# Graph attention layer with top-two mixture-of-experts feed-forward network

A Trainium2 kernel in raw Bass, and a series of changes to it. Each change is traced through the code, then its result is given.

The attention phase walks 128 tiles in 32 groups of four as a software pipeline: `pair_blocks` calls `step(g, q)` on VectorE, ScalarE and TensorE, and each step works on several groups at different stages. Scores, probabilities and outputs pass through PSUM buffers `S`, `PT`, `OD` and `ON`, while the projections, transposes and router logits take turns in the single bank `M0`. Named semaphores count finished groups or tiles, and `m0_free` walks `M0_ORDER` backwards to find the semaphore that says the previous user of `M0` has been read. GpSimd normalises, builds masks and scatters rows, and the sync queue moves data to and from DRAM. Later phases route tokens, run the shared and routed experts and combine the results with the residual.

## The inputs

The reference program's inputs, by name, type and shape:

~~~text
x: float32 [128, 128, 128]
adj: float32 [128, 128, 128]
L0_gnn_Wq: float32 [128, 128]
L0_gnn_bq: float32 [128]
L0_gnn_Wk: float32 [128, 128]
L0_gnn_bk: float32 [128]
L0_gnn_Wv: float32 [128, 128]
L0_gnn_bv: float32 [128]
L0_gnn_Wo: float32 [128, 128]
L0_gnn_bo: float32 [128]
L0_ffn_Wr: float32 [128, 8]
L0_ffn_W1s: float32 [128, 512]
L0_ffn_b1s: float32 [512]
L0_ffn_W2s: float32 [512, 128]
L0_ffn_b2s: float32 [128]
L0_ffn_W1p: float32 [8, 128, 512]
L0_ffn_b1p: float32 [8, 512]
L0_ffn_W2p: float32 [8, 512, 128]
L0_ffn_b2p: float32 [8, 128]
~~~

## The kernel

This version passes the check below. Parts that the changes do not touch are left out, as marked.

~~~python
from contextlib import ExitStack
import concourse.bass as bass
from concourse import mybir
ALU = mybir.AluOpType
ACT = mybir.ActivationFunctionType
AX_X = mybir.AxisListType.X
F32 = mybir.dt.float32
U32 = mybir.dt.uint32
I32 = mybir.dt.int32
F16 = mybir.dt.float16
BF16 = mybir.dt.bfloat16
P = 128
NT = 128
GT = 4
NG = NT // GT
H = 8
HD = 16
VW = 2 * HD
HH = H // 2
NEG = -9000000000000000.0
EPS = 1e-5
E = 8
EA = E + 1
FC = 4
F = FC * P
TOP = 2
SHARED = E
UT = GT * P
WHOLE = TOP * NT * P // UT - E
HALF = UT // 2
NU = WHOLE + (TOP * NT * P - WHOLE * UT) // HALF + E
ROW = P + 2
REGION = NT * P + UT
assert REGION % P == 0 and (E - 1) * REGION // P + NT <= 2048
BLANK = E * REGION
SENT = NG - 5
KEPT = SENT + 2
SCALE_COLS = (NT + 1) * E
XS = 64.0
WS = 64.0
HS = 16.0
def attention_phase(nc, ctx, d, x_res, x_rows, row_words, logits, rt, row_sent, xT_dram, slots_dram):
    def sb(name, shape, dt=F32):
        return ctx.enter_context(nc.sbuf_tensor(name, shape, dt))
    def ps(name, shape, dt=F32):
        return ctx.enter_context(nc.psum_tensor(name, shape, dt))
    def sem(name):
        return ctx.enter_context(nc.semaphore(name))
# ... lines 49 to 71 left out
    QT = sb("QT", [P, 2, GT * P])
    KT = sb("KT", [P, 2, 2, GT * P])
    V = sb("V", [P, 2, GT, H, VW])
# ... lines 75 to 94 left out
    S = ps("S", [P, 4, 512])
    PT = ps("PT", [P, HH, P])
    OD = ps("OD", [P, 512])
    ON = ps("ON", [P, 512])
    M0 = ps("M0", [P, 512])
    S_heads = S[:, :, 0:2 * P].rearrange("p r (e k) -> p r e k", e=2)
    RANK = ON[:, H * VW:H * VW + GT * E].rearrange("p (j e) -> p j e", e=E)
    ON_heads = ON[:, 0:H * VW].rearrange("p (h c) -> p h c", h=H)
    consts = sem("consts")
    prep = sem("prep")
    bias_ps = sem("bias_ps")
    x_loaded = [sem("x_loaded0"), sem("x_loaded1")]
    adj_loaded = [sem("adj_loaded0"), sem("adj_loaded1")]
    names = ["bn1_done", "aggr1", "xn_ready", "mask_ready", "bias_added", "xT_ps", "xT_sb", "q_ps", "q_sb",
             "k_ps", "k_sb", "k_even", "v_ps", "v_sb", "aT_ps", "aT_sb", "out_ps", "x2_done", "bn2_done", "aggr2", "rs1_done", "rs2_done", "ve1_done", "ve2_done", "rows_kept", "xc1_done", "xc2_done",
             "xs2_done", "hi_done", "split_done", "x2T_in", "lg_ps", "lg_sb",
             "top_done", "eq_done", "keyed", "key_done", "pick_done", "rest_done", "rank_ps", "counted", "slot_terms", "slot_ready",
             "s_ps", "max_done", "sub_done", "exp_done", "pt_ps", "pt_sb", "pv_ps", "o_sb", "on_ps", "rec_done", "norm_done"]
    s = {n: sem(n) for n in names}
    def wait(eng, name, count):
        if not (isinstance(count, int) and count <= 0):
            eng.wait_ge(s[name], count)
    def set_up(eng, g):
        if not isinstance(g, int):
            eng.wait_ge(prep, 4)
    def has(g, off=0, n=NG):
        return not isinstance(g, int) or 0 <= g - off < n
    M0_ORDER = [("aT", 2, "aT_sb"), ("out", 2, "x2_done"), ("xT", -1, "xT_sb"),
                ("Q", -1, "q_sb"), ("K", -1, "k_sb"), ("V", -1, "v_sb"), ("lg", 3, "lg_sb")]
    def m0_free(pe, task, g):
        at = [t[0] for t in M0_ORDER].index(task)
        while True:
            at -= 1
            if at < 0:
                at, g = len(M0_ORDER) - 1, g - 1
                if isinstance(g, int) and g < -1:
                    return
            _, off, emptied = M0_ORDER[at]
            if has(g, off):
                wait(pe, emptied, g - off + 1)
                return
# ... lines 136 to 138 left out
    NCONST = 13
# ... lines 140 to 143 left out
    def _(sp):
# ... lines 145 to 152 left out
        def load_x(g, q):
            if not isinstance(g, int) or g >= 2:
                sp.wait_ge(x_loaded[q], g // 2 * 16 if isinstance(g, int) else (g - q) * 8)
            sp.dma_start(x_res[:, bass.ds(g * GT, GT), :],
                         d["x"][bass.ds(g * GT, GT)].rearrange("b t c -> t b c")).then_inc(x_loaded[q], 16)
        def load_adj(g, q):
            wait(sp, "mask_ready", g - 1)
            sp.dma_start(adj[:, q], d["adj"][bass.ds(g * GT, GT)].rearrange("b t c -> t b c")).then_inc(adj_loaded[q], 16)
        def store_xT(g, q):
            wait(sp, "x2T_in", (g + 1) * GT * 16)
            sp.dma_start(xT_dram[bass.ds(g, 1)].rearrange("o p a t -> p o a t"),
                         xT[:, q].unsqueeze(1)).then_inc(xT_stored[q], 16)
        def keep_rows(g):
            wait(sp, "split_done", g + 1)
            sp.dma_start(x_rows[:, bass.ds(g * GT, GT), 0:2 * P], x16[:].rearrange("p j a c -> p j (a c)"))\
                .then_inc(s["rows_kept"], 16)
        def turn_rows(g, q):
            for j in range(GT):
# ... lines 171 to 202 left out
        for g in range(NG - 6, NG):
            store_xT(g, g % 2)
            if g + 1 < NG:
                keep_rows(g + 1)
                turn_rows(g + 1, (g + 1) % 2)
        sp.wait_ge(s["rows_kept"], 16 * NG)
        sp.wait_ge(xT_stored[0], 16 * NG // 2)
        sp.wait_ge(xT_stored[1], 16 * NG // 2)
    def pair_blocks(eng, step):
        step(-1, 1)
        step(0, 0)
        step(1, 1)
        step(2, 0)
        step(3, 1)
        with eng.Fori(2, NG // 2 - 1) as r:
            step(2 * r, 0)
            step(2 * r + 1, 1)
        step(NG - 2, 0)
        step(NG - 1, 1)
        step(NG, 0)
        step(NG + 1, 1)
        step(NG + 2, 0)
    @nc_block.gpsimd
    def _(pool):
# ... lines 227 to 233 left out
        def norm1(g, q):
            wait(pool, "aggr1", g + 1)
            wait(pool, "xT_ps", g)
            pool.tensor_scalar(ve1[:], mv1[:, q, :, 1], EPS, None, ALU.add).then_inc(s["ve1_done"], 1)
            wait(pool, "ve1_done", g + 1)
            pool.tensor_tensor(rs1[:, q], ve1[:], half[:], ALU.pow).then_inc(s["rs1_done"], 1)
            xg = x_res[:, bass.ds(g * GT, GT), :]
            pool.wait_ge(s["rs1_done"], 1)
            pool.tensor_tensor(xn[:], xg, mv1[:, q, :, 0:1].to_broadcast([P, GT, P]),
                               ALU.subtract).then_inc(s["xc1_done"], 1)
            wait(pool, "rs1_done", g + 1)
            wait(pool, "xc1_done", g + 1)
            pool.tensor_tensor(xn[:], xn[:], rs1[:, q].unsqueeze(2).to_broadcast([P, GT, P]),
                               ALU.mult).then_inc(s["xn_ready"], 1)
# ... lines 248 to 253 left out
        def split(g):
            wait(pool, "aggr2", g + 1)
            wait(pool, "split_done", g)
            pool.tensor_scalar(ve2[:], mv2[:, :, 1], EPS, 1.0 / (XS * XS), ALU.add, ALU.mult).then_inc(s["ve2_done"], 1)
            wait(pool, "ve2_done", g + 1)
            pool.tensor_tensor(rs2s[:], ve2[:], half[:], ALU.pow).then_inc(s["rs2_done"], 1)
            pool.tensor_tensor(xc2[:], x_res[:, bass.ds(g * GT, GT), :], mv2[:, :, 0:1].to_broadcast([P, GT, P]),
                               ALU.subtract).then_inc(s["xc2_done"], 1)
            wait(pool, "rs2_done", g + 1)
            wait(pool, "xc2_done", g + 1)
            pool.tensor_tensor(xc2[:], xc2[:], rs2s[:].unsqueeze(2).to_broadcast([P, GT, P]),
                               ALU.mult).then_inc(s["xs2_done"], 1)
# ... lines 266 to 268 left out
            if g >= 2:
                pool.wait_ge(xT_stored[g % 2], g // 2 * 16)
            wait(pool, "rows_kept", 16 * g)
            wait(pool, "xs2_done", g + 1)
            pool.tensor_copy(x16[:, :, 0], xc2[:]).then_inc(s["hi_done"], 1)
            wait(pool, "hi_done", g + 1)
            pool.tensor_tensor(x16[:, :, 1], xc2[:], x16[:, :, 0], ALU.subtract).then_inc(s["split_done"], 1)
        def mask(g, q):
            pool.wait_ge(adj_loaded[q], (g // 2 + 1) * 16)
            wait(pool, "s_ps", (g - 1) * GT)
            pool.tensor_scalar(negmask[:, q], adj[:, q], 0.0, NEG, ALU.is_le, ALU.mult).then_inc(s["mask_ready"], 1)
        def scatter(g, j, paced=None):
            if paced is not None and paced < NT:
                wait(pool, "s_ps", paced + 1)
            wait(pool, "slot_ready", g + 1)
            wait(pool, "rows_kept", 16 * (g + 1))
            if g:
                pool.wait_ge(row_sent[j], 16 * g)
            pool.indirect_dma_start(slots_dram, bass.IndirectOffsetOnAxis(ap=rt.pair_slot[:, g * GT + j, 0:1], axis=0),
                                    row_words[:, g * GT + j, :], None).then_inc(row_sent[j], 16)
        mask(0, 0)
        norm1(0, 0)
# ... lines 291 to 310 left out
    def _(dve):
        dve.wait_ge(consts, 16 * NCONST)
        dve.wait_ge(prep, 4)
        dve.tensor_scalar(wr64[:], wr[:], WS, None, ALU.mult).then_inc(prep, 1)
        dve.tensor_scalar(bv_mat[:], ones[:], cols[:, 2:3], None, ALU.mult).then_inc(prep, 1)
        dve.tensor_scalar(qb[:], cols[:, 0:1], 0.25, None, ALU.mult).then_inc(prep, 1)
        dve.tensor_scalar(kb[:], parity[:], cols[:, 1:2], None, ALU.mult).then_inc(prep, 1)
        dve.wait_ge(prep, 8)
        dve.tensor_copy(wr16[:, 0], wr64[:]).then_inc(prep, 1)
        dve.wait_ge(prep, 9)
        dve.tensor_tensor(wr16[:, 1], wr64[:], wr16[:, 0], ALU.subtract).then_inc(prep, 1)
        dve.wait_ge(ids_set, 1)
        dve.tensor_scalar(phase, distance, E - 1, None, ALU.bitwise_and).then_inc(scan_steps, 1)
        dve.wait_ge(scan_steps, 1)
        dve.tensor_scalar(rt.later[:], phase, 0.0, None, ALU.is_equal).then_inc(scan_steps, 1)
        dve.wait_ge(scan_steps, 2)
        dve.scalar_tensor_tensor(out=rt.later[:], in0=distance, scalar=float(E), in1=rt.later[:],
                                 op0=ALU.is_ge, op1=ALU.mult).then_inc(scan_steps, 1)
        dve.tensor_copy(rt.before[:], xc2[:, 0]).then_inc(scan_steps, 1)
        dve.memset(rt.ones[:], 1.0).then_inc(scan_steps, 1)
        dve.tensor_scalar(rt.base[:], rt.keys[:], -float(REGION), float(E * REGION), ALU.mult, ALU.add).then_inc(scan_steps, 1)
        dve.wait_ge(scan_steps, 6)
        dve.tensor_scalar(count[:, 0], rt.base[:], 1.0 / P, None, ALU.mult).then_inc(s["counted"], 1)
        dve.wait_ge(bias_ps, 1)
        dve.tensor_tensor(out_bias[:], M0[:, 0:P], bo_rows[:], ALU.add).then_inc(prep, 1)
        def stats1(g, q):
            set_up(dve, g)
            dve.wait_ge(x_loaded[q], (g // 2 + 1) * 16 if isinstance(g, int) else (g - q) * 8 + 16)
            wait(dve, "xn_ready", g - 1)
            wait(dve, "aggr1", g)
            for j in range(GT):
                last = dve.bn_stats(bn1[:, j, :], x_res[:, g * GT + j, :])
            last.then_inc(s["bn1_done"], 1)
        def gather1(g, q):
            wait(dve, "bn1_done", g + 1)
            if not isinstance(g, int):
                dve.memset(turn[:], 0.0)
            for j in range(GT):
                last = dve.bn_aggr(mv1[:, q, j, :], bn1[:, j, :])
            last.then_inc(s["aggr1"], 1)
        def keep_K(g, q):
            wait(dve, "k_ps", g + 1)
            dve.tensor_scalar(KT[:, q, 0], M0[:, :], parity[:, 0:1], kb[:, 0:1], ALU.mult, ALU.add).then_inc(s["k_even"], 1)
        def residual(g):
            wait(dve, "out_ps", g + 1)
            wait(dve, "bias_added", g + 1)
            xg = x_res[:, bass.ds(g * GT, GT), :]
            dve.tensor_tensor(xg, M0[:, :].rearrange("p (j c) -> p j c", j=GT), xg, ALU.add).then_inc(s["x2_done"], 1)
        def stats2(g):
            set_up(dve, g)
            wait(dve, "x2_done", g + 1)
            wait(dve, "aggr2", g)
            for j in range(GT):
                last = dve.bn_stats(bn2[:, j, :], x_res[:, g * GT + j, :])
            last.then_inc(s["bn2_done"], 1)
        def gather2(g):
            set_up(dve, g)
            wait(dve, "bn2_done", g + 1)
            wait(dve, "xs2_done", g)
            for j in range(GT):
                last = dve.bn_aggr(mv2[:, j, :], bn2[:, j, :])
            last.then_inc(s["aggr2"], 1)
        def normalise(t, g, q, j):
            wait(dve, "on_ps", t + 1)
            wait(dve, "norm_done", t)
            dve.reciprocal(rden[:], ON_heads[:, :, HD]).then_inc(s["rec_done"], 1)
            wait(dve, "rec_done", t + 1)
            if j == 0:
                wait(dve, "aT_ps", g - 1)
            dve.tensor_tensor(attn[:, q, j], ON_heads[:, :, 0:HD], rden[:].unsqueeze(2).to_broadcast([P, H, HD]),
                              ALU.mult).then_inc(s["norm_done"], 1)
        def softmax_shift(t, b):
            wait(dve, "s_ps", t + 1)
            wait(dve, "sub_done", t)
            dve.tensor_reduce(smax[:].rearrange("p (r e) -> p r e", e=2), S_heads, AX_X, ALU.max).then_inc(s["max_done"], 1)
            wait(dve, "max_done", t + 1)
            wait(dve, "pt_ps", 2 * (t - 1))
            dve.tensor_tensor(probs[:, b].rearrange("p (r e) k -> p r e k", e=2), S_heads,
                              smax[:].rearrange("p (r e) -> p r e", e=2).unsqueeze(3).to_broadcast([P, 4, 2, P]),
                              ALU.subtract).then_inc(s["sub_done"], 1)
        def choose(g, q):
            set_up(dve, g)
            lg = logits[:, bass.ds(g * GT, GT), :]
            top = rt.top1[:, bass.ds(g * GT, GT)]
            keys = rt.keys[:].unsqueeze(1).to_broadcast([P, GT, E])
            wait(dve, "lg_sb", g + 1)
            dve.tensor_reduce(top, lg, AX_X, ALU.max).then_inc(s["top_done"], 1)
            set_up(dve, g)
            wait(dve, "top_done", g + 1)
            dve.tensor_tensor(eq[:], lg, top.unsqueeze(2).to_broadcast([P, GT, E]), ALU.is_equal).then_inc(s["eq_done"], 1)
            wait(dve, "eq_done", g + 1)
            dve.tensor_tensor(eq[:], eq[:], keys, ALU.mult).then_inc(s["keyed"], 1)
        def pick_first(g, q):
            set_up(dve, g)
            lg = logits[:, bass.ds(g * GT, GT), :]
            keys = rt.keys[:].unsqueeze(1).to_broadcast([P, GT, E])
            wait(dve, "keyed", g + 1)
            dve.tensor_reduce(key[:], eq[:], AX_X, ALU.max).then_inc(s["key_done"], 1)
            wait(dve, "key_done", g + 1)
            dve.tensor_tensor(pick[:, q, 0:GT], key[:].unsqueeze(2).to_broadcast([P, GT, E]), keys,
                              ALU.is_equal).then_inc(s["pick_done"], 1)
            set_up(dve, g)
            wait(dve, "pick_done", g + 1)
            dve.scalar_tensor_tensor(out=lg, in0=pick[:, q, 0:GT], scalar=-3.0e38, in1=lg,
                                     op0=ALU.mult, op1=ALU.add).then_inc(s["rest_done"], 1)
        def place(g, q, turned):
            wait(dve, "rank_ps", g + 1)
            wait(dve, "on_ps", turned)
            dve.tensor_tensor(eq[:], RANK, pick[:, q, 0:GT], ALU.mult).then_inc(s["slot_terms"], 1)
            with nc.allow_low_precision(reason="whole numbers up to 2048"):
                dve.tensor_reduce(count[:, 1 - q], pick[:, q].rearrange("p j e -> p e j"), AX_X, ALU.add).then_inc(s["counted"], 1)
            set_up(dve, g)
            wait(dve, "slot_terms", g + 1)
            with nc.allow_low_precision(reason="whole numbers below 2 ** 24"):
                dve.tensor_reduce(rt.pair_slot[:, bass.ds(g * GT, GT), 0], eq[:], AX_X, ALU.add).then_inc(s["slot_ready"], 1)
        def step(g, q):
            if isinstance(g, int) and g == -1:
                stats1(0, 0)
                gather1(0, 0)
                stats1(1, 1)
                gather1(1, 1)
                keep_K(0, 0)
                return
            for j in range(GT):
                t = g * GT + j
                if j == 0 and has(g, -2):
                    stats1(g + 2, q)
                if j == 2 and has(g, 2):
                    stats2(g - 2)
                if j == 3 and has(g, -1):
                    keep_K(g + 1, 1 - q)
                if has(t, 0, NT):
                    softmax_shift(t, j % 2)
                if j == 1 and has(g, 2):
                    residual(g - 2)
                if j == 3 and has(g, 2):
                    gather2(g - 2)
                if j == 3 and has(g, 4):
                    place(g - 4, q, min(t - 2, NT) if isinstance(t, int) else t - 2)
                if has(t, 3, NT):
                    normalise(t - 3, g if j == 3 else g - 1, q if j == 3 else 1 - q, (j - 3) % GT)
                if j == 1 and has(g, 4):
                    choose(g - 4, q)
                if j == 2 and has(g, 4):
                    pick_first(g - 4, q)
                if j == 0 and has(g, -2):
                    gather1(g + 2, q)
        pair_blocks(dve, step)
        choose(NG - 1, (NG - 1) % 2)
        pick_first(NG - 1, (NG - 1) % 2)
        place(NG - 1, (NG - 1) % 2, NT)
    @nc_block.scalar
    def _(act):
        act.wait_ge(prep, 8)
        def evac(task, g, q):
            if task == "xT":
                wait(act, "xT_ps", g + 1)
                act.activation(xnT[:], M0[:, :], ACT.Copy).then_inc(s["xT_sb"], 1)
            elif task == "Q":
                wait(act, "q_ps", g + 1)
                act.activation(QT[:, q], M0[:, :], ACT.Identity, bias=qb[:], scale=0.25).then_inc(s["q_sb"], 1)
            elif task == "K":
                wait(act, "k_ps", g + 1)
                wait(act, "k_even", g + 1)
                act.activation(KT[:, q, 1], M0[:, :], ACT.Identity, bias=kb[:, 1:2],
                               scale=parity[:, 1:2]).then_inc(s["k_sb"], 1)
            elif task == "V":
                wait(act, "v_ps", g + 1)
                act.activation(V[:, q, :, :, 0:HD].rearrange("p j h c -> p (j h) c"),
                               M0[:, :].rearrange("p (j c) -> p j c", c=HD), ACT.Copy).then_inc(s["v_sb"], 1)
            elif task == "aT":
                wait(act, "aT_ps", g + 1)
                act.activation(attnT[:], M0[:, :], ACT.Copy).then_inc(s["aT_sb"], 1)
            elif task == "lg":
                set_up(act, g)
                wait(act, "lg_ps", g + 1)
                act.activation(logits[:, bass.ds(g * GT, GT), :], M0[:, 0:GT * E].rearrange("p (j e) -> p j e", e=E),
                               ACT.Copy, scale=1.0 / (XS * WS)).then_inc(s["lg_sb"], 1)
        def keep_transposed(t, half):
            wait(act, "pt_ps", 2 * t + half + 1)
            if half == 0:
                wait(act, "pv_ps", t - 1)
            return PT[:, :, :]
        def step(g, q):
            for j in range(GT):
                t = g * GT + j
                b = {0: ("lg", g - 4, q), 1: None, 2: ("xT", g + 1, 1 - q), 3: ("K", g + 1, 1 - q)}[j]
                a = {0: ("aT", g - 2, q), 1: None, 2: ("Q", g + 1, 1 - q), 3: ("V", g + 1, 1 - q)}[j]
                if b and has(b[1]):
                    evac(*b)
                if has(t, 1, NT):
                    act.activation(pT[:, (j - 1) % 2, 0:HH], keep_transposed(t - 1, 0), ACT.Copy).then_inc(s["pt_sb"], 1)
                if a and has(a[1]):
                    evac(*a)
                if has(t, 1, NT):
                    act.activation(pT[:, (j - 1) % 2, HH:H], keep_transposed(t - 1, 1), ACT.Copy).then_inc(s["pt_sb"], 1)
                if has(t, 0, NT):
                    wait(act, "sub_done", t + 1)
                    pr = probs[:, j % 2]
                    act.activation(pr, pr, ACT.Exp).then_inc(s["exp_done"], 1)
                if has(t, 2, NT):
                    wait(act, "pv_ps", t - 1)
                    act.activation(oT[:], OD[:, 0:2 * P].rearrange("p (a t) -> p a t", a=2), ACT.Copy).then_inc(s["o_sb"], 1)
        pair_blocks(act, step)
        evac("lg", NG - 1, (NG - 1) % 2)
    @nc_block.tensor
    def _(pe):
        pe.wait_ge(prep, 8)
        pe.matmul(M0[:, 0:P], bv_mat[:], wo[:], start=True, stop=True).then_inc(bias_ps, 1)
        pe.wait_ge(prep, 11)
        def m0_task(task, g, q, step_g):
            if task == "xT":
                wait(pe, "xn_ready", g + 1)
                m0_free(pe, task, step_g)
                for j in range(GT):
                    mm = pe.transpose(M0[:, j * P:(j + 1) * P], xn[:, j], ident[:])
                mm.then_inc(s["xT_ps"], 1)
            elif task in "QK":
                m0_free(pe, task, step_g)
                mm = pe.matmul(M0[:, :], (wq if task == "Q" else wk)[:], xnT[:], start=True, stop=True)
                mm.then_inc(s["q_ps" if task == "Q" else "k_ps"], 1)
            elif task == "V":
                m0_free(pe, task, step_g)
                wait(pe, "k_even", g + 1)
                for j in range(GT):
                    mm = pe.matmul(M0[:, j * P:(j + 1) * P], xnT[:, j * P:(j + 1) * P], wv[:], start=True, stop=True)
                mm.then_inc(s["v_ps"], 1)
            elif task == "aT":
                wait(pe, "norm_done", (g + 1) * GT)
                m0_free(pe, task, step_g)
                for j in range(GT):
                    mm = pe.transpose(M0[:, j * P:(j + 1) * P], attn[:, q, j].rearrange("p h c -> p (h c)"), ident[:])
                mm.then_inc(s["aT_ps"], 1)
            elif task == "out":
                wait(pe, "aT_sb", g + 1)
                m0_free(pe, task, step_g)
                for j in range(GT):
                    mm = pe.matmul(M0[:, j * P:(j + 1) * P], attnT[:, j * P:(j + 1) * P], wo[:], start=True, stop=True)
                mm.then_inc(s["out_ps"], 1)
            elif task == "lg":
                wait(pe, "x2T_in", (g + 1) * GT * 16)
# ... lines 552 to 557 left out
        def rank(g, q, tiles):
            wait(pe, "pick_done", g + 1)
            wait(pe, "counted", g + 1)
            wait(pe, "norm_done", tiles)
            pe.matmul(RANK, rt.before[:], pick[:, q, 0:GT], start=True, stop=False)
            pe.matmul(RANK, rt.ones[:], pick[:, q, GT].unsqueeze(1).to_broadcast([P, GT, E]), start=False, stop=False)
            for j in range(GT - 1):
                mm = pe.matmul(RANK[:, j + 1:GT], rt.ones[:], pick[:, q, j].unsqueeze(1).to_broadcast([P, GT - 1 - j, E]),
                               start=False, stop=j == GT - 2)
            mm.then_inc(s["rank_ps"], 1)
        def step(g, q):
            for j in range(GT):
                t = g * GT + j
                tasks = {0: (None, ("aT", g - 2, q), None), 1: (None, ("out", g - 2, q), None),
                         2: (("xT", g + 1, 1 - q), ("Q", g + 1, 1 - q), ("K", g + 1, 1 - q)),
                         3: (None, ("V", g + 1, 1 - q), ("lg", g - 3, 1 - q))}[j]
                if has(t, 0, NT):
                    if j == 0:
                        wait(pe, "k_sb", g + 1)
                        wait(pe, "k_even", g + 1)
                        wait(pe, "mask_ready", g + 1)
                    wait(pe, "sub_done", t)
                    for r in range(4):
                        rows = slice(32 * r, 32 * r + 32)
                        pe.matmul(S_heads[:, r], QT[rows, q, j * P:(j + 1) * P], KT[rows, q, :, j * P:(j + 1) * P],
                                  start=True, stop=False)
                    for r in range(4):
                        mm = pe.matmul(S_heads[:, r], identb[:], negmask[:, q, j].unsqueeze(1).to_broadcast([P, 2, P]),
                                       start=False, stop=True)
                    mm.then_inc(s["s_ps"], 1)
                if j == 3 and has(g, 4):
                    rank(g - 4, q, min(t - 3, NT) if isinstance(t, int) else t - 3)
                if tasks[0] and has(tasks[0][1]):
                    m0_task(*tasks[0], g)
                if has(t, 1, NT):
# ... lines 593 to 610 left out
                if has(t, 2, NT):
                    vq, vj = (q, j - 2) if j >= 2 else (1 - q, j + 2)
                    if vj == 0:
                        wait(pe, "v_sb", g + 1)
                    wait(pe, "pt_sb", 2 * (t - 1))
                    wait(pe, "o_sb", t - 2)
                    for a in range(2):
                        for r in range(HH):
                            mm = pe.matmul(OD[VW * r:VW * r + VW, a * P:(a + 1) * P], V[:, vq, vj, HH * a + r],
                                           pT[:, j % 2, HH * a + r], start=True, stop=True)
                    mm.then_inc(s["pv_ps"], 1)
                if tasks[2] and has(tasks[2][1]):
                    m0_task(*tasks[2], g)
        pair_blocks(pe, step)
        rank(NG - 1, (NG - 1) % 2, NT)
def router_phase(nc, ctx, d, f, rt, logits, row_words, row_sent, xT_dram, slots_dram):
    def sb(name, shape, dt=F32):
        return ctx.enter_context(nc.sbuf_tensor(name, shape, dt))
    def sem(name):
        return ctx.enter_context(nc.semaphore(name))
    CH = 8
    CT = NT // CH
    eq = f.h16[:, 0, 0].rearrange("p c t -> p (c t)").bitcast(F32).rearrange("p (t e) -> p t e", e=E)
    pick2 = f.h16[:, 0, 1, 0:2].rearrange("p c t -> p (c t)").rearrange("p (t e) -> p t e", e=E)
# ... lines 635 to 637 left out
    NB = EA * FC + EA
    bias_rows = sb("bias_rows", [NB, P])
    R = f.Y[:, :].rearrange("p b j c -> p b (j c)")
# ... lines 641 to 654 left out
    def _(sp):
        sp.dma_start(f.hid[:, 0], d["W1s"]).then_inc(w_loaded[0], 16)
        sp.dma_start(f.hid[:, 1].rearrange("p (c d) -> p c d", c=FC),
                     d["W2s"].rearrange("(c p) d -> p c d", p=P)).then_inc(w_loaded[1], 16)
        sp.dma_start(f.ident[:], d["ident"]).then_inc(c_loaded, 16)
        sp.dma_start(bias_rows[0:E * FC], d["b1p"].rearrange("e (c p) -> (e c) p", p=P)).then_inc(c_loaded, 16)
        sp.dma_start(bias_rows[E * FC:EA * FC], d["b1s"].rearrange("(c p) -> c p", p=P)).then_inc(c_loaded, 16)
        sp.dma_start(bias_rows[EA * FC:EA * FC + E], d["b2p"]).then_inc(c_loaded, 16)
        sp.dma_start(bias_rows[EA * FC + E:NB], d["b2s"].unsqueeze(0)).then_inc(c_loaded, 16)
        for u in range(2):
            sp.dma_start(f.xT[:, u].unsqueeze(1), xT_dram[u:u + 1].rearrange("o p a t -> p o a t"))\
                .then_inc(f.xT_ready[u], 16)
    @block.scalar
    def _(act):
        for n, parts in enumerate(shared_parts):
            st = f.hid[:, n]
            act.wait_ge(w_loaded[n], 16)
            act.activation(st, st, ACT.Copy, scale=WS).then_inc(w_scaled, 1)
            act.wait_ge(w_scaled, n + 1)
            act.activation(parts[0], st, ACT.Copy).then_inc(w_hi, 1)
        act.wait_ge(biases_ps, 1)
        act.activation(f.biases[:], f.B6[:, 0:NB], ACT.Copy).then_inc(biases_sb, 1)
        act.wait_ge(diff_ready, 1)
        act.activation(rt.e2[:], diff[:], ACT.Exp).then_inc(exp2_ready, 1)
        act.wait_ge(exp2_ready, 1)
    @block.gpsimd
    def _(pool):
        for g in range(SENT, KEPT):
            if g == KEPT - 1:
                for n, parts in enumerate(shared_parts):
                    pool.wait_ge(w_hi, n + 1)
                    pool.tensor_tensor(parts[1], f.hid[:, n], parts[0], ALU.subtract).then_inc(w_lo, 1)
            for j in range(GT):
                pool.wait_ge(row_sent[j], 16 * g)
                pool.indirect_dma_start(slots_dram, bass.IndirectOffsetOnAxis(ap=rt.pair_slot[:, g * GT + j, 0:1], axis=0),
                                        row_words[:, g * GT + j, :], None).then_inc(row_sent[j], 16)
        for j in range(GT):
            pool.wait_ge(row_sent[j], 16 * KEPT)
        pool.tensor_copy(row_words[:, 0:KEPT * GT, P:P + 1], row_words[:, 0:KEPT * GT, P + 1:P + 2]).then_inc(second_ids, 1)
        pool.wait_ge(second_ids, 1)
        pool.wait_ge(w_lo, 2)
# ... lines 696 to 722 left out
    def _(dve):
        steps = [0]
        def then(ins):
            steps[0] += 1
            ins.then_inc(routed, 1)
            dve.wait_ge(routed, steps[0])
        def wide(v):
            return v.unsqueeze(2).to_broadcast([P, NT, E])
        def over_tiles(v):
            return v.unsqueeze(1).to_broadcast([P, NT, E])
        keys = over_tiles(rt.keys[:])
        then(dve.tensor_reduce(m2[:], logits[:], AX_X, ALU.max))
        dve.tensor_tensor(diff[:], m2[:], rt.top1[:], ALU.subtract).then_inc(diff_ready, 1)
        then(dve.tensor_tensor(eq, logits[:], wide(m2[:]), ALU.is_equal))
        then(dve.tensor_tensor(eq, eq, keys, ALU.mult))
        then(dve.tensor_reduce(key[:], eq, AX_X, ALU.max))
        dve.tensor_tensor(pick2, wide(key[:]), keys, ALU.is_equal).then_inc(pick2_ready, 1)
        dve.wait_ge(counts_ps, 1)
        dve.tensor_copy(counts, chunk_counts.unsqueeze(2).to_broadcast([P, CH, P])).then_inc(counts_sb, 1)
        dve.wait_ge(ranks_ps, 1)
        then(dve.tensor_tensor(eq, R_tiles, pick2, ALU.mult))
        with nc.allow_low_precision(reason="whole numbers below 2 ** 24"):
            then(dve.tensor_reduce(rt.pair_slot[:, :, 1], eq, AX_X, ALU.add))
        then(dve.tensor_copy(rt.tot[:], totals))
class Ffn:
    def __init__(self, nc, ctx, logits):
        def ps(name, shape, dt=F32):
            return ctx.enter_context(nc.psum_tensor(name, shape, dt))
        def sb(name, shape, dt=F32):
            return ctx.enter_context(nc.sbuf_tensor(name, shape, dt))
# ... lines 753 to 769 left out
    def semaphores(self, nc, ctx, kind):
        def sem(name):
            return ctx.enter_context(nc.semaphore(f"{name}_{kind}"))
# ... lines 773 to 811 left out
    def activate(self, act, u, e, b, w=UT):
        def hi(c):
            act.wait_ge(self.gelu_done, u * FC + c + 1)
            if c == 0 and not (isinstance(u, int) and u < 2):
                act.wait_ge(self.y_ps, u - 1)
            act.activation(self.h16[:, b, 0, c, 0:w], self.hid[:, c, 0:w], ACT.Copy, scale=HS).then_inc(self.hi_done, 1)
        for c in range(FC):
            act.wait_ge(self.z_ps, u * FC + c + 1)
# ... lines 820 to 825 left out
            act.activation(self.hid[:, c, 0:w], self.Z[:, c, 0:w], ACT.Gelu, bias=self.b1[:, e, c:c + 1],
                           scale=1.0 / (XS * WS)).then_inc(self.gelu_done, 1)
        hi(FC - 1)
    def lows(self, dve, u, b, w=UT):
# ... lines 830 to 833 left out
def shared_phase(nc, ctx, d, f, rt, x_res, pair_weight, x_rows, row_words, row_sent, xT_dram, slots_dram):
    def sb(name, shape, dt=F32):
        return ctx.enter_context(nc.sbuf_tensor(name, shape, dt))
    def sem(name):
        return ctx.enter_context(nc.semaphore(name))
    NW = TOP * E
    NS = 4
# ... lines 841 to 844 left out
    FREED = 7
    STAGE = 12
# ... lines 847 to 868 left out
    U = NG
# ... lines 870 to 876 left out
    def _(sp):
        sp.dma_start(unit_ids[:], d["unit-ids"].unsqueeze(0)).then_inc(c_loaded, 16)
        sp.dma_start(blank[:, P:P + 1], d["no_pair"]).then_inc(c_loaded, 16)
        def stage_weight(n):
# ... lines 881 to 884 left out
        def blank_rows(at):
            sp.dma_start(slots_dram[bass.ds(at, UT), :].rearrange("(p j) c -> p j c", p=P),
                         blank[:].unsqueeze(1).to_broadcast([P, GT, ROW])).then_inc(blanked, 16)
        staged = 0
        for u in range(2, U):
# ... lines 890 to 906 left out
    def _(pool):
# ... lines 908 to 910 left out
        def scatter(t, k):
            j = t % GT
            pool.wait_ge(row_sent[j], 16 * (k * NG + t // GT))
            pool.indirect_dma_start(slots_dram, bass.IndirectOffsetOnAxis(ap=rt.pair_slot[:, t, k:k + 1], axis=0),
                                    row_words[:, t, :], None).then_inc(row_sent[j], 16)
        firsts = NG - KEPT
        seconds = 0
# ... lines 918 to 936 left out
    def _(pe):
        def unit(u, b):
            pe.wait_ge(f.xT_ready[b], u * 8 + 16 if b == 0 else u * 8 + 8)
            f.hidden(pe, u, SHARED, b)
            if not (isinstance(u, int) and u < 1):
                f.output(pe, u - 1, SHARED, 1 - b)
            if not (isinstance(u, int) and u < 2):
                f.back(pe, u - 2, b)
        unit(0, 0)
        unit(1, 1)
        unit(2, 0)
        unit(3, 1)
        with pe.Fori(2, U // 2) as r:
            unit(2 * r, 0)
            unit(2 * r + 1, 1)
        f.back(pe, U - 2, 0)
        f.output(pe, U - 1, SHARED, 1)
        f.back(pe, U - 1, 1)
    @block.scalar
    def _(act):
        def unit(u, b):
            f.activate(act, u, SHARED, b)
        unit(0, 0)
        unit(1, 1)
        with act.Fori(1, U // 2) as r:
            unit(2 * r, 0)
            unit(2 * r + 1, 1)
    @block.vector
    def _(dve):
# ... lines 966 to 1024 left out
        def split_weight(n):
            hi, lo = w_parts(n)
            dve.wait_ge(w_staged[n % NS], 16 * (n // NS + 1))
            dve.tensor_scalar(hi, stage[:, n % NS], WS, None, ALU.mult).then_inc(w_hi, 1)
            dve.wait_ge(w_hi, n + 1)
            dve.scalar_tensor_tensor(out=lo, in0=stage[:, n % NS], scalar=WS, in1=hi,
# ... lines 1031 to 1051 left out
def routed_phase(nc, ctx, d, f, x_rows, unit_expert, unit_start, slots_dram, pairs_dram):
    def sem(name):
        return ctx.enter_context(nc.semaphore(name))
    f.semaphores(nc, ctx, "r")
    spare = x_rows[:, :, :].rearrange("p t c -> p (t c)")
    NY = 2
    NIN = 8
    LEAD = 6
# ... lines 1060 to 1070 left out
    U = NU
# ... lines 1072 to 1087 left out
    def _(sp):
        def load(u, n, w, w1, w2):
            if not early(u, LEAD):
                sp.wait_ge(f.back_read, u + 1 - LEAD)
            row = sp.value_load(unit_start[0:1, bass.ds(u, 1)], min_val=0, max_val=BLANK)
            sp.dma_start_transpose(f.xT[:, n, :, 0:w], slot_halves[bass.ds(row, w), 0:2 * P]).then_inc(turned[n], 16)
            sp.dma_start(pair_of[n][:, 0:w // P].unsqueeze(2), slots_dram[bass.ds(row, w), P:P + 1].rearrange("(j p) o -> p j o", p=P),
                         allow_slow_non_contiguous=True)\
                .then_inc(numbers_in[n], 16)
        octets(sp, load)
    @block.gpsimd
    def _(pool):
        def send(u, n, w, w1, w2):
            pool.wait_ge(f.back_read, u + 1)
            pool.wait_ge(numbers_in[n], turns(u, n, NIN) + 16)
            f.take_wait(pool, u)
            for j in range(w // P):
                pool.indirect_dma_start(
                    pairs_dram,
                    bass.IndirectOffsetOnAxis(ap=pair_of[n][:, j:j + 1], axis=0),
                    y_sb[n % NY][:, j], None,
                    bounds_check=TOP * NT * P - 1, oob_is_err=False).then_inc(sent[n % NY], 16)
        octets(pool, send)
        for n in range(NY):
            pool.wait_ge(sent[n], 16 * (WHOLE * GT + (NU - WHOLE) * HALF // P) // NY)
    @block.tensor
    def _(pe):
        def expert(u):
            return pe.value_load(unit_expert[0:1, bass.ds(u, 1)], min_val=0, max_val=E - 1)
        def unit(u, n, w, w1, w2):
            pe.wait_ge(turned[n], turns(u, n, NIN) + 16)
            f.hidden(pe, u, expert(u), n, w)
            if not early(u, 1):
                f.output(pe, u - 1, expert(u - 1), 1 - n % 2, w1)
            if not early(u, 2):
                f.back(pe, u - 2, n % 2, w2)
        octets(pe, unit)
        f.back(pe, U - 2, 0, HALF)
        f.output(pe, U - 1, expert(U - 1), 1, HALF)
        f.back(pe, U - 1, 1, HALF)
    @block.scalar
    def _(act):
        def unit(u, n, w, w1, w2):
            e = act.value_load(unit_expert[0:1, bass.ds(u, 1)], min_val=0, max_val=E - 1)
            f.activate(act, u, e, n % 2, w)
        octets(act, unit)
    @block.vector
    def _(dve):
        def sends_before(u, n, w):
            if w == UT:
                return turns(u, n, NY) * GT
            return turns(WHOLE, 0, NY) * GT + (turns(u, n, NY) - turns(WHOLE, 0, NY)) * (HALF // P)
        def keep_y(u, n, w):
            dve.wait_ge(f.back_ps, u + 1)
            if not early(u, NY):
                dve.wait_ge(sent[n], sends_before(u, n, w))
            dve.tensor_copy(y_sb[n][:, 0:w // P], f.B7[:, 0:w].rearrange("p (j c) -> p j c", c=P)).then_inc(f.back_read, 1)
        def keep_yT(u, b, w):
            e = dve.value_load(unit_expert[0:1, bass.ds(u, 1)], min_val=0, max_val=E - 1)
            f.keep_yT(dve, u, bass.ds(e, 1), b, w)
        def unit(u, n, w, w1, w2):
            f.lows(dve, u, n % 2, w)
            if not early(u, 1):
                keep_yT(u - 1, 1 - n % 2, w1)
            if not early(u, 2):
                keep_y(u - 2, n % NY, w2)
        octets(dve, unit)
        keep_y(U - 2, 0, HALF)
        keep_yT(U - 1, 1, HALF)
        keep_y(U - 1, 1, HALF)
def combine_phase(nc, ctx, x_res, pair_weight, pairs_dram, out):
    def sem(name):
        return ctx.enter_context(nc.semaphore(name))
    CT = 8
    NB = 3
    y = ctx.enter_context(nc.sbuf_tensor("y_pairs", [P, NB, TOP, CT, P], F32))
# ... lines 1164 to 1169 left out
    def _(sp):
        for i in range(steps):
            if i >= NB:
                sp.wait_ge(both_added, i - NB + 1)
            for k in range(TOP):
                sp.dma_start(y[:, i % NB, k], pairs[:, k, i * CT:(i + 1) * CT, :]).then_inc(loaded[i % NB], 16)
    @block.scalar
    def _(act):
        for i in range(steps):
            act.wait_ge(both_added, i + 1)
            act.dma_start(out[i * CT:(i + 1) * CT].rearrange("b t c -> t b c"),
                          x_res[:, i * CT:(i + 1) * CT, :]).then_inc(stored, 16)
        act.wait_ge(stored, 16 * steps)
    @block.vector
    def _(dve):
        for i in range(steps):
            dve.wait_ge(loaded[i % NB], 16 * TOP * (i // NB + 1))
            for k in range(TOP):
                if k:
                    dve.wait_ge(first_added, i + 1)
                for t in range(CT):
                    xt = x_res[:, i * CT + t, :]
                    ins = dve.scalar_tensor_tensor(out=xt, in0=y[:, i % NB, k, t],
                                                   scalar=pair_weight[:, i * CT + t, k:k + 1], in1=xt,
                                                   op0=ALU.mult, op1=ALU.add)
                ins.then_inc(both_added if k else first_added, 1)
class Routing:
    def __init__(self, nc, ctx):
        def sb(name, shape, dt=F32):
            return ctx.enter_context(nc.sbuf_tensor(name, shape, dt))
# ... lines 1200 to 1211 left out
def build(nc, d, out):
    xT_dram = nc.dram_tensor("xT_dram", (NG, P, 2, UT), F16).ap()
    slots_dram = nc.dram_tensor("slots_dram", (BLANK + UT, ROW), U32).ap()
    pairs_dram = nc.dram_tensor("pairs_dram", (TOP * NT * P, P), F32).ap()
    with ExitStack() as whole:
        def sb(name, shape, dt=F32, ctx=whole):
            return ctx.enter_context(nc.sbuf_tensor(name, shape, dt))
        x_res = sb("x_res", [P, NT, P])
        pair_weight = sb("pair_weight", [P, NT, TOP])
        with ExitStack() as mid:
# ... lines 1222 to 1225 left out
            row_sent = [mid.enter_context(nc.semaphore(f"row_sent{i}")) for i in range(GT)]
# ... lines 1227 to 1238 left out
_INS = ["x", "adj"] + ["L0_gnn_" + n for n in ("Wq", "bq", "Wk", "bk", "Wv", "bv", "Wo", "bo")] + \
       ["L0_ffn_" + n for n in ("Wr", "W1s", "b1s", "W2s", "b2s", "W1p", "b1p", "W2p", "b2p")]
def kernel(**inputs):
# ... lines 1242 to 1258 left out
    for name, a in arrays.items():
        fed[f"in_{name}_dram"] = a
        d[name.split("_")[-1] if name in _INS else name] = nc.dram_tensor(
            f"in_{name}_dram", a.shape, _mybir.dt.from_np(a.dtype), kind="ExternalInput").ap()
    out = nc.dram_tensor("out_0_dram", (NT, P, P), _mybir.dt.float32, kind="ExternalOutput").ap()
# ... lines 1264 to 1267 left out
~~~

## The check

Each version is built for the chip and then run in the instruction-level simulator with its race detector on. The run must end, and the outputs must be finite and agree with the reference within bounds. A version can fail by a data race (a PSUM bank conflict among them), a semaphore race, a deadlock, NaN or inf, wrong values, a read of memory that it has not written, or a refusal by the build. The simulator fills memory that was never written with NaN and refuses most reads of bytes that still belong to an earlier tile.

## Change 1, to the kernel above

~~~diff
--- before.py
+++ after.py
@@ -400,10 +400,6 @@
             dve.tensor_tensor(eq[:], lg, top.unsqueeze(2).to_broadcast([P, GT, E]), ALU.is_equal).then_inc(s["eq_done"], 1)
             wait(dve, "eq_done", g + 1)
             dve.tensor_tensor(eq[:], eq[:], keys, ALU.mult).then_inc(s["keyed"], 1)
-        def pick_first(g, q):
-            set_up(dve, g)
-            lg = logits[:, bass.ds(g * GT, GT), :]
-            keys = rt.keys[:].unsqueeze(1).to_broadcast([P, GT, E])
             wait(dve, "keyed", g + 1)
             dve.tensor_reduce(key[:], eq[:], AX_X, ALU.max).then_inc(s["key_done"], 1)
             wait(dve, "key_done", g + 1)
@@ -443,21 +439,18 @@
                     softmax_shift(t, j % 2)
                 if j == 1 and has(g, 2):
                     residual(g - 2)
-                if j == 3 and has(g, 2):
-                    gather2(g - 2)
                 if j == 3 and has(g, 4):
                     place(g - 4, q, min(t - 2, NT) if isinstance(t, int) else t - 2)
                 if has(t, 3, NT):
                     normalise(t - 3, g if j == 3 else g - 1, q if j == 3 else 1 - q, (j - 3) % GT)
                 if j == 1 and has(g, 4):
                     choose(g - 4, q)
-                if j == 2 and has(g, 4):
-                    pick_first(g - 4, q)
                 if j == 0 and has(g, -2):
                     gather1(g + 2, q)
+                if j == 2 and has(g, 2):
+                    gather2(g - 2)
         pair_blocks(dve, step)
         choose(NG - 1, (NG - 1) % 2)
-        pick_first(NG - 1, (NG - 1) % 2)
         place(NG - 1, (NG - 1) % 2, NT)
     @nc_block.scalar
     def _(act):
@@ -471,7 +464,6 @@
                 act.activation(QT[:, q], M0[:, :], ACT.Identity, bias=qb[:], scale=0.25).then_inc(s["q_sb"], 1)
             elif task == "K":
                 wait(act, "k_ps", g + 1)
-                wait(act, "k_even", g + 1)
                 act.activation(KT[:, q, 1], M0[:, :], ACT.Identity, bias=kb[:, 1:2],
                                scale=parity[:, 1:2]).then_inc(s["k_sb"], 1)
             elif task == "V":
~~~

The change folds `pick_first` into `choose`, moves `gather2(g - 2)` from `j == 3` to the end of `j == 2`, and removes ScalarE's `k_even` wait before its K evacuation. Two things are to be checked: whether ScalarE's read of `M0` for K and `keep_K`'s read never occupy that bank together, and whether `gather2`'s `xs2_done` wait can always be met at its new position.

TensorE's K matmul raises `k_ps` once per group. For group 0, VectorE's `keep_K(0, 0)` waits for `k_ps` >= 1 and reads `M0[:, :]`. ScalarE's K evacuation, at `j == 3` of `step(-1, 1)`, now has only `wait(act, "k_ps", g + 1)`, also 1, and reads the same `M0[:, :]`. `M0` holds 512 fp32 values per partition, 2048 bytes, one whole bank over 128 partitions. One increment releases both readers. The V task's waits on `k_sb` and `k_even` hold TensorE back, not one reader against the other.

`gather2(g - 2)` waits for `bn2_done` >= g - 1, raised by `stats2(g - 2)` earlier in the same `j == 2` pass, and for `xs2_done` >= g - 2, raised by `split(g - 3)`. Ahead of that increment `split` depends on VectorE through `aggr2` >= g - 2, which `gather2(g - 3)` raises one step earlier.

The two reads of `M0` stay unordered. The Trainium skill's page "PSUM — Partial Sum Buffer" counts simultaneous reads by two engines in one bank and quadrant as a collision that returns wrong data, so a chip is harmed too.

Verdict: it fails with a data race.

Result: the version failed with a data race.

~~~text
PsumBankConflict: PSUM bank conflict (core 0): Activation READ(M0) and the earlier DVE READ(M0) both use PSUM bank 7, partitions 0-31, and nothing orders them: the earlier instruction is DVE instruction #31 and engine Activation is only synchronized with DVE instructions through #22. Two engines may not access one 2048-byte PSUM bank within the same 32-partition quadrant at the same time, reads included and whether or not their bytes overlap (here partitions 0-127 on DVE and 0-127 on Activation): the bank is one single-ported RAM per partition and the hardware does not arbitrate. On trn2 the NEFF runs to completion and NRT reports TRAINIUM_NC_ERROR_TYPE_PSUM_COLLISION (NRT_EXEC_COMPLETED_WITH_ERR, code 1004), a colliding read can return corrupted data and a colliding Activation or DVE write is mostly dropped; measured for every pairing of a PE write, an Activation read or write and a DVE read or write in one block, clean across quadrants and across banks. Order the two with a semaphore wait, or put them on different banks. (neuron-cc's scheduler fences such pairs, in a pass concourse does not run; Tile serializes the accesses to each PSUM bank.)
[cut]
~~~

## Change 2, to the kernel above

~~~diff
--- before.py
+++ after.py
@@ -400,10 +400,6 @@
             dve.tensor_tensor(eq[:], lg, top.unsqueeze(2).to_broadcast([P, GT, E]), ALU.is_equal).then_inc(s["eq_done"], 1)
             wait(dve, "eq_done", g + 1)
             dve.tensor_tensor(eq[:], eq[:], keys, ALU.mult).then_inc(s["keyed"], 1)
-        def pick_first(g, q):
-            set_up(dve, g)
-            lg = logits[:, bass.ds(g * GT, GT), :]
-            keys = rt.keys[:].unsqueeze(1).to_broadcast([P, GT, E])
             wait(dve, "keyed", g + 1)
             dve.tensor_reduce(key[:], eq[:], AX_X, ALU.max).then_inc(s["key_done"], 1)
             wait(dve, "key_done", g + 1)
@@ -443,21 +439,18 @@
                     softmax_shift(t, j % 2)
                 if j == 1 and has(g, 2):
                     residual(g - 2)
-                if j == 3 and has(g, 2):
-                    gather2(g - 2)
                 if j == 3 and has(g, 4):
                     place(g - 4, q, min(t - 2, NT) if isinstance(t, int) else t - 2)
                 if has(t, 3, NT):
                     normalise(t - 3, g if j == 3 else g - 1, q if j == 3 else 1 - q, (j - 3) % GT)
                 if j == 1 and has(g, 4):
                     choose(g - 4, q)
-                if j == 2 and has(g, 4):
-                    pick_first(g - 4, q)
                 if j == 0 and has(g, -2):
                     gather1(g + 2, q)
+                if j == 2 and has(g, 2):
+                    gather2(g - 2)
         pair_blocks(dve, step)
         choose(NG - 1, (NG - 1) % 2)
-        pick_first(NG - 1, (NG - 1) % 2)
         place(NG - 1, (NG - 1) % 2, NT)
     @nc_block.scalar
     def _(act):
@@ -531,7 +524,6 @@
                 mm.then_inc(s["q_ps" if task == "Q" else "k_ps"], 1)
             elif task == "V":
                 m0_free(pe, task, step_g)
-                wait(pe, "k_even", g + 1)
                 for j in range(GT):
                     mm = pe.matmul(M0[:, j * P:(j + 1) * P], xnT[:, j * P:(j + 1) * P], wv[:], start=True, stop=True)
                 mm.then_inc(s["v_ps"], 1)
~~~

The change folds `pick_first` into `choose`, moves `gather2(g - 2)` from `j == 3` to the end of `j == 2`, and removes TensorE's `k_even` wait before the V matmuls. Two things are to be checked: whether `keep_K`'s read of `M0` is finished before those matmuls overwrite it, and whether `gather2`'s `xs2_done` wait can always be met at its new position.

For group n, `keep_K` raises `k_even` to n + 1 from the `tensor_scalar` that reads `M0`; the Trainium skill's page "PSUM — Partial Sum Buffer" states that engine-attached increments fire on completion. ScalarE's K evacuation keeps `wait(act, "k_even", g + 1)` before its own read and then raises `k_sb` to n + 1. V of group n runs in TensorE's step n - 1, where `m0_free` steps back to `("K", -1, "k_sb")` and waits for (n - 1) + 1 + 1 = n + 1. The V matmuls thus stand behind `k_sb`, which stands behind `k_even`, and both reads are over.

In step g, `gather2(g - 2)` now comes before two calls that it used to follow, `keep_K(g + 1, 1 - q)` and `softmax_shift` of tile 4g + 3. It needs `bn2_done` >= g - 1, from `stats2(g - 2)` earlier in the `j == 2` pass, and `xs2_done` >= g - 2, from `split(g - 3)`. Before that increment `split` depends on VectorE through `aggr2` >= g - 2, raised by `gather2(g - 3)` one step earlier. Neither bypassed call feeds a wait that `split` makes before it; the order of GpSimd's calls is among the lines left out.

The folded waits on `keyed`, `key_done` and `pick_done` are met by VectorE's own preceding lines.

Verdict: it passes the check.

Result: the version passed the check.

## Change 3, on top of change 2

~~~diff
--- before.py
+++ after.py
@@ -106,7 +106,7 @@
     x_loaded = [sem("x_loaded0"), sem("x_loaded1")]
     adj_loaded = [sem("adj_loaded0"), sem("adj_loaded1")]
     names = ["bn1_done", "aggr1", "xn_ready", "mask_ready", "bias_added", "xT_ps", "xT_sb", "q_ps", "q_sb",
-             "k_ps", "k_sb", "k_even", "v_ps", "v_sb", "aT_ps", "aT_sb", "out_ps", "x2_done", "bn2_done", "aggr2", "rs1_done", "rs2_done", "ve1_done", "ve2_done", "rows_kept", "xc1_done", "xc2_done",
+             "k_ps", "k_sb", "v_ps", "v_sb", "aT_ps", "aT_sb", "out_ps", "x2_done", "bn2_done", "aggr2", "rs1_done", "rs2_done", "ve1_done", "ve2_done", "rows_kept", "xc1_done", "xc2_done",
              "xs2_done", "hi_done", "split_done", "x2T_in", "lg_ps", "lg_sb",
              "top_done", "eq_done", "keyed", "key_done", "pick_done", "rest_done", "rank_ps", "counted", "slot_terms", "slot_ready",
              "s_ps", "max_done", "sub_done", "exp_done", "pt_ps", "pt_sb", "pv_ps", "o_sb", "on_ps", "rec_done", "norm_done"]
@@ -119,8 +119,8 @@
             eng.wait_ge(prep, 4)
     def has(g, off=0, n=NG):
         return not isinstance(g, int) or 0 <= g - off < n
-    M0_ORDER = [("aT", 2, "aT_sb"), ("out", 2, "x2_done"), ("xT", -1, "xT_sb"),
-                ("Q", -1, "q_sb"), ("K", -1, "k_sb"), ("V", -1, "v_sb"), ("lg", 3, "lg_sb")]
+    M0_ORDER = [("aT", 2, "aT_sb"), ("lg", 4, "lg_sb"), ("out", 2, "x2_done"), ("xT", -1, "xT_sb"),
+                ("Q", -1, "q_sb"), ("K", -1, "k_sb"), ("V", -1, "v_sb")]
     def m0_free(pe, task, g):
         at = [t[0] for t in M0_ORDER].index(task)
         while True:
@@ -348,9 +348,6 @@
             for j in range(GT):
                 last = dve.bn_aggr(mv1[:, q, j, :], bn1[:, j, :])
             last.then_inc(s["aggr1"], 1)
-        def keep_K(g, q):
-            wait(dve, "k_ps", g + 1)
-            dve.tensor_scalar(KT[:, q, 0], M0[:, :], parity[:, 0:1], kb[:, 0:1], ALU.mult, ALU.add).then_inc(s["k_even"], 1)
         def residual(g):
             wait(dve, "out_ps", g + 1)
             wait(dve, "bias_added", g + 1)
@@ -425,7 +422,6 @@
                 gather1(0, 0)
                 stats1(1, 1)
                 gather1(1, 1)
-                keep_K(0, 0)
                 return
             for j in range(GT):
                 t = g * GT + j
@@ -433,8 +429,6 @@
                     stats1(g + 2, q)
                 if j == 2 and has(g, 2):
                     stats2(g - 2)
-                if j == 3 and has(g, -1):
-                    keep_K(g + 1, 1 - q)
                 if has(t, 0, NT):
                     softmax_shift(t, j % 2)
                 if j == 1 and has(g, 2):
@@ -464,7 +458,7 @@
                 act.activation(QT[:, q], M0[:, :], ACT.Identity, bias=qb[:], scale=0.25).then_inc(s["q_sb"], 1)
             elif task == "K":
                 wait(act, "k_ps", g + 1)
-                wait(act, "k_even", g + 1)
+                act.activation(KT[:, q, 0], M0[:, :], ACT.Identity, bias=kb[:, 0:1], scale=parity[:, 0:1])
                 act.activation(KT[:, q, 1], M0[:, :], ACT.Identity, bias=kb[:, 1:2],
                                scale=parity[:, 1:2]).then_inc(s["k_sb"], 1)
             elif task == "V":
@@ -487,7 +481,7 @@
         def step(g, q):
             for j in range(GT):
                 t = g * GT + j
-                b = {0: ("lg", g - 4, q), 1: None, 2: ("xT", g + 1, 1 - q), 3: ("K", g + 1, 1 - q)}[j]
+                b = {0: None, 1: ("lg", g - 4, q), 2: ("xT", g + 1, 1 - q), 3: ("K", g + 1, 1 - q)}[j]
                 a = {0: ("aT", g - 2, q), 1: None, 2: ("Q", g + 1, 1 - q), 3: ("V", g + 1, 1 - q)}[j]
                 if b and has(b[1]):
                     evac(*b)
@@ -560,13 +554,12 @@
         def step(g, q):
             for j in range(GT):
                 t = g * GT + j
-                tasks = {0: (None, ("aT", g - 2, q), None), 1: (None, ("out", g - 2, q), None),
+                tasks = {0: (None, ("aT", g - 2, q), ("lg", g - 4, q)), 1: (None, ("out", g - 2, q), None),
                          2: (("xT", g + 1, 1 - q), ("Q", g + 1, 1 - q), ("K", g + 1, 1 - q)),
-                         3: (None, ("V", g + 1, 1 - q), ("lg", g - 3, 1 - q))}[j]
+                         3: (None, ("V", g + 1, 1 - q), None)}[j]
                 if has(t, 0, NT):
                     if j == 0:
                         wait(pe, "k_sb", g + 1)
-                        wait(pe, "k_even", g + 1)
                         wait(pe, "mask_ready", g + 1)
                     wait(pe, "sub_done", t)
                     for r in range(4):
@@ -614,6 +607,7 @@
                 if tasks[2] and has(tasks[2][1]):
                     m0_task(*tasks[2], g)
         pair_blocks(pe, step)
+        m0_task("lg", NG - 1, (NG - 1) % 2, NG + 3)
         rank(NG - 1, (NG - 1) % 2, NT)
 def router_phase(nc, ctx, d, f, rt, logits, row_words, row_sent, xT_dram, slots_dram):
     def sb(name, shape, dt=F32):
~~~

The change replaces `keep_K` and `k_even` with a second ScalarE activation, and moves the `lg` task behind `aT` one step later, with a tail call. Two things are to be checked: whether `M0_ORDER` matches TensorE's issue order so that `m0_free` awaits the last reader of `M0`, tail included, and whether `k_sb` alone covers both halves of `KT`.

TensorE's tuples give, in step g, aT(g - 2) then lg(g - 4) at `j == 0`, out(g - 2) at `j == 1`, xT, Q and K of g + 1 at `j == 2`, and V at `j == 3`. `M0_ORDER` lists the seven tasks in that order. From step 4 on, out waits for `lg_sb` >= g - 3, which ScalarE raises at the start of `j == 1` from matmuls issued at `j == 0`.

With NG = 32, the last step, 34, issues lg of group 30. The tail passes 35: aT fails `has`, then V, K, Q, xT and out fail at 34, and lg gives `lg_sb` >= 34 - 4 + 1 = 31. ScalarE raises 31 in its step 34, ahead of its closing `evac("lg", NG - 1, (NG - 1) % 2)`, so nothing waits in a circle.

The first K activation writes `KT[:, q, 0]` without an increment; the second writes `KT[:, q, 1]` and raises `k_sb`. The Trainium skill's page "PSUM — Partial Sum Buffer" describes ScalarE's queue as strict FIFO, so that increment stands behind both halves and both reads of `M0`. The scores and V's `m0_free` wait on `k_sb`.

Verdict: it passes the check.

Result: the version passed the check.

## Change 4, on top of change 2

~~~diff
--- before.py
+++ after.py
@@ -524,6 +524,7 @@
                 mm.then_inc(s["q_ps" if task == "Q" else "k_ps"], 1)
             elif task == "V":
                 m0_free(pe, task, step_g)
+                wait(pe, "k_even", g + 1)
                 for j in range(GT):
                     mm = pe.matmul(M0[:, j * P:(j + 1) * P], xnT[:, j * P:(j + 1) * P], wv[:], start=True, stop=True)
                 mm.then_inc(s["v_ps"], 1)
~~~

The change adds a TensorE wait for `k_even` to reach `g + 1` after `m0_free` and before the V matmuls. Two things are to be checked: whether `keep_K` can always raise `k_even` to that count without needing anything TensorE issues after the wait, and whether both readers of K in `M0`, `keep_K` and ScalarE's evacuation, are finished before V overwrites it.

`keep_K` for group n waits for `k_ps` >= n + 1, raised by the K matmul at `j == 2` of TensorE's step n - 1, one pass ahead of V at `j == 3`. For group 0 VectorE calls `keep_K(0, 0)` in `step(-1, 1)` and returns, so no `softmax_shift` with its `s_ps` wait stands in front. For later groups the call opens VectorE's `j == 3` pass, and the `softmax_shift` before it needs scores that TensorE issued at `j == 2`.

The added wait is also met on arrival. `m0_free` has already waited for `k_sb` >= n + 1, and ScalarE raises that only after its own `wait(act, "k_even", g + 1)`. `keep_K` runs once in `step(-1, 1)` and once in each of steps 0 to 30, so 32 increments meet the last V's count of 32.

`k_even` is raised by the `tensor_scalar` that reads `M0`, and `k_sb` by the activation that reads it. TensorE holds both at n + 1 before the V matmuls write, and ScalarE's `k_even` wait keeps the two reads apart.

Verdict: it passes the check.

Result: the version passed the check.
